# A change to a kernel

A Trainium2 kernel in raw Bass. Each change is traced through the code before it is run; then its result is given, and at the end why.

## The kernel

This version passes the check below.

~~~python
from contextlib import ExitStack
from math import sqrt
import concourse.bass as bass
from concourse import mybir
def gnn_pair_kernel(nc, x, adj, W1, b1, W2, b2, gamma, beta, Ww, Wb, aw, ab, out):
    F32 = mybir.dt.float32
    ALU = mybir.AluOpType
    ACT = mybir.ActivationFunctionType
    B, S, H = x.shape
    K = W2.shape[0]
    EPS = 1e-5
    UNIT = 8
    UNITS = S // UNIT
    QUART = 4
    QUARTS = S // QUART
    QPU = UNIT // QUART
    HRING = 4
    YRING = 4
    GROUPS, GROUP = 4, 32
    LAST = S - 1
    PEEL, LOOP_END, BODY = 6, B - 2, 8
    CHUNK = 4
    CHUNKS = GROUP // CHUNK
    POOL_WEIGHTS_UNIT, POOL_RESIDUAL_UNIT = 5, 6
    SUM_AT = {u: c for c, u in enumerate((4, 6, 7, 9, 10, 12, 13, 15))}
    ctx = ExitStack()
    with ctx:
        def sb(name, shape):
            return ctx.enter_context(nc.sbuf_tensor(name, shape, F32))
        def ps(name, shape):
            return ctx.enter_context(nc.psum_tensor(name, shape, F32))
        def sem(name):
            return ctx.enter_context(nc.semaphore(name))
        w1a, w1b = sb("w1a", [H, K]), sb("w1b", [H, K])
        w2, w2T = sb("w2", [K, K]), sb("w2T", [K, K])
        b1c, b2col, gcol = sb("b1c", [K, 1]), sb("b2col", [K, 1]), sb("gcol", [K, 1])
        beta_rows = sb("beta_rows", [S, K])
        ww, wbc = sb("ww", [K, K]), sb("wbc", [K, 1])
        a1c, a2c, abc = sb("a1c", [K, 1]), sb("a2c", [K, 1]), sb("abc", [S, 1])
        ident, ones = sb("ident", [S, S]), sb("ones", [S, S])
        house, centre = sb("house", [K, K]), sb("centre", [K, K])
        basis, basis_half = sb("basis", [K, K]), sb("basis_half", [K, K])
        b2c, b2c_rep = sb("b2c", [K, 1]), sb("b2c_rep", [K, S])
        gdiag = sb("gdiag", [K, K])
        a1rep, a2rep, wbrep, a12 = sb("a1rep", [K, S]), sb("a2rep", [K, S]), sb("wbrep", [K, S]), sb("a12", [K, 1])
        w_pair = sb("w_pair", [K, K])
        w_back = sb("w_back", [K, K])
        v1row, v2row = sb("v1row", [S, K]), sb("v2row", [S, K])
        score_c = sb("score_c", [S, 1])
        bnorm = sb("bnorm", [S, 1])
        epsc = sb("epsc", [S, 1])
        x_in, adj_in = sb("x_in", [S, 2, H]), sb("adj_in", [S, 2, S])
        x_res, adj_res = sb("x_res", [S, 2, H]), sb("adj_res", [S, 2, S])
        adj_sum, beta_part, x_beta = sb("adj_sum", [S, 1]), sb("beta_part", [S, H]), sb("x_beta", [S, H])
        s_ij, e_ij, s_terms = sb("s_ij", [S, 2]), sb("e_ij", [S, 2]), sb("s_terms", [S, 2, K])
        x1s = sb("x1s", [S, K + 1])
        vsum, vmean = sb("vsum", [S, 2]), sb("vmean", [S, 2])
        xT = sb("xT", [H, S])
        adjT, adjS = sb("adjT", [S, 2, S]), sb("adjS", [S, 2, S])
        aT, bT = sb("aT", [K, 2, S]), sb("bT", [K, 2, S])
        h = sb("h", [K, HRING, UNIT, S])
        y = sb("y", [S, 2, S, K])
        squares = ctx.enter_context(nc.sbuf_tensor("squares", [S, YRING, QUART, K], mybir.dt.bfloat16))
        q = sb("q", [S, 2, S])
        ln_v = sb("ln_v", [S, S])
        rstd = sb("rstd", [S, S])
        wz = sb("wz", [S, GROUPS, CHUNKS, GROUP])
        part = sb("part", [S, CHUNK])
        o_sb, oT_sb = sb("o_sb", [S, K]), sb("oT_sb", [K, S])
        x1e = sb("x1e", [S, K + 1])
        st1, mv1, ln1, rs1 = sb("st1", [S, 6]), sb("mv1", [S, 2]), sb("ln1", [S, 1]), sb("rs1", [S, 1])
        rz = sb("rz", [S, 1])
        st2, mv2, ln2, rs2 = sb("st2", [S, 6]), sb("mv2", [S, 2]), sb("ln2", [S, 1]), sb("rs2", [S, 1])
        x_out = sb("x_out", [S, K])
        y_ps = [ps(f"y_ps{n}", [S, QUART, K]) for n in range(YRING)]
        agg_ps = ps("agg_ps", [S, 512])
        prep_ps = ps("prep_ps", [S, 4, 128])
        tail_ps = ps("tail_ps", [S, 4, 128])
        att_ps = ps("att_ps", [S, 512])
        v = tail_ps[:, 2, :]
        x1p = att_ps[:, 2 * K:3 * K]
        z_e, z_r = att_ps[:, K + 1:K + 2], att_ps[:, K + 2:K + 3]
        x2p = att_ps[:, 3 * K:4 * K]
        s_w, s_w1 = sem("weights_loaded"), sem("first_layer_weights_loaded")
        s_const = sem("constants_built")
        s_setup_pe = sem("setup_products")
        s_setup_dve = sem("setup_vector_steps")
        s_ready = sem("setup_done")
        s_two, s_zero, s_part = sem("twos_preset"), sem("wz_zeroed"), sem("parts_marked")
        x_loaded, adj_loaded, xres_loaded, stored = (
            [sem(f"{n}_{p}") for p in range(2)] for n in ("x_loaded", "adj_loaded", "xres_loaded", "out_stored"))
        xT_ps_s, adjT_ps_s, adjT_sb_s = sem("xT_in_psum"), sem("adjT_in_psum"), sem("adjT_in_sbuf")
        ab_ps_s, ab_sb_s = sem("ab_in_psum"), sem("ab_in_sbuf")
        u_ready, h_ready = sem("preact_ready"), sem("h_ready")
        y_in_psum, y_stored, q_done = sem("y_in_psum"), sem("y_stored"), sem("q_done")
        v_ready, ln_v_ready, rstd_ready, w_ready, adjS_ready = sem("v_ready"), sem("ln_v_ready"), sem("rstd_ready"), sem("w_ready"), sem("adjS_ready")
        agg_done, o_part, o_stored, oT_ps_s, oT_sb_s, f_ps_s = sem("agg_done"), sem("o_part"), sem("o_stored"), sem("oT_in_psum"), sem("oT_in_sbuf"), sem("f_in_psum")
        x1p_ready, st1_ready, mv1_ready, ln1_ready, rs1_ready = sem("x1p_ready"), sem("st1_ready"), sem("mv1_ready"), sem("ln1_ready"), sem("rs1_ready")
        x1_ready, e_ready, x1s_ready, att_done = sem("x1_ready"), sem("exp_ready"), sem("x1s_ready"), sem("attention_in_psum")
        z_e_ready, z_r_ready = sem("row_sum_scaled"), sem("row_sum_inverted")
        rz_ready, x2p_ready, st2_ready, mv2_ready, ln2_ready, rs2_ready = sem("rz_ready"), sem("x2p_ready"), sem("st2_ready"), sem("mv2_ready"), sem("ln2_ready"), sem("rs2_ready")
        adj_sum_ready, beta_part_ready, x_beta_ready, sj_ready, si_ready = (
            sem(n) for n in ("adj_sum_ready", "beta_part_ready", "x_beta_ready", "sj_ready", "si_ready"))
        s_passed = sem("statistics_wait_passed")
        out_ready = sem("out_ready")
        def run_slots(engine, slot):
            for t in range(PEEL):
                slot(t, t // 2, t % 2, True, True, t >= 1, t >= 2, min(t, 4))
            with engine.Fori(0, (LOOP_END - PEEL) // BODY) as turn:
                for s in range(PEEL, PEEL + BODY):
                    slot(turn * BODY + s, turn * (BODY // 2) + s // 2, s % 2, True, True, True, True, 4)
            for t in range(LOOP_END, B + 2):
                slot(t, t // 2, t % 2, t < B, t + 1 < B, t <= B, True, 4)
        def nth16(half, p, off):
            return (half + (p + off) // 2 + 1) * 16
        block = ctx.enter_context(nc.Block())
        @block.sync
        def _(sp):
            for b in range(2):
                sp.dma_start(x_in[:, b, :], x[b]).then_inc(x_loaded[b], 16)
                sp.dma_start(adj_in[:, b, :], adj[b]).then_inc(adj_loaded[b], 16)
                if b == 0:
                    sp.dma_start(w1a[:], W1[0:H, :]).then_inc(s_w1, 16)
                    sp.dma_start(w1b[:], W1[H:2 * H, :]).then_inc(s_w1, 16)
                    sp.dma_start(b1c[:], b1.rearrange("(p o) -> p o", o=1)).then_inc(s_w1, 16)
            def slot(t, half, p, pairs, prep, gather, tail, early):
                if pairs and not (isinstance(t, int) and t + 2 >= B):
                    sp.wait_ge(xT_ps_s, t + 1)
                    sp.dma_start(x_in[:, p, :], x[bass.ds(t + 2, 1)].rearrange("o s h -> (o s) h")).then_inc(x_loaded[p], 16)
                    sp.wait_ge(adjT_ps_s, t + 1)
                    sp.dma_start(adj_in[:, p, :], adj[bass.ds(t + 2, 1)].rearrange("o s h -> (o s) h")).then_inc(adj_loaded[p], 16)
                if gather:
                    if early >= 3:
                        sp.wait_ge(x_beta_ready, t - 2)
                    sp.dma_start(x_res[:, 1 - p, :], x[bass.ds(t - 1, 1)].rearrange("o s h -> (o s) h")).then_inc(xres_loaded[1 - p], 16)
                    sp.dma_start(adj_res[:, 1 - p, :], adj[bass.ds(t - 1, 1)].rearrange("o s h -> (o s) h")).then_inc(xres_loaded[1 - p], 16)
                if tail:
                    sp.wait_ge(out_ready, t - 1)
                    sp.dma_start(out[bass.ds(t - 2, 1)].rearrange("o s h -> (o s) h"), x_out[:]).then_inc(stored[p], 16)
            run_slots(sp, slot)
            for p in range(2):
                sp.wait_ge(stored[p], 16 * (B // 2))
        @block.gpsimd
        def _(pool):
            nc.gpsimd.memset(ident[:], 0.0).then_inc(s_const, 1)
            nc.gpsimd.memset(house[:], -1.0 / (K - sqrt(K))).then_inc(s_const, 1)
            nc.gpsimd.memset(ones[:], 1.0).then_inc(s_const, 1)
            pool.wait_ge(s_const, 3)
            nc.gpsimd.affine_select(out=ident[:], in_=ident[:], compare_op=ALU.not_equal, fill=1.0, base=0,
                                    pattern=[[-1, S]], channel_multiplier=1).then_inc(s_const, 1)
            nc.gpsimd.affine_select(out=house[:], in_=house[:], compare_op=ALU.not_equal, fill=1.0 / sqrt(K),
                                    base=-(K - 1), pattern=[[0, K]], channel_multiplier=1).then_inc(s_const, 1)
            nc.gpsimd.memset(epsc[:], EPS).then_inc(s_const, 1)
            def pair_weights(t, p, early):
                pool.wait_ge(rstd_ready, t)
                pool.wait_ge(adjT_sb_s, t)
                if early >= 2:
                    pool.wait_ge(agg_done, (t - 1) * CHUNKS)
                else:
                    pool.wait_ge(s_zero, 1)
                if early >= 3:
                    pool.wait_ge(att_done, t - 2)
                flat = wz[:]
                columns = bass.AP(flat.tensor, flat.offset,
                                  [list(flat.ap[0]), [CHUNKS * GROUP, GROUPS], [GROUP + CHUNK, CHUNKS], [1, CHUNK]])
                nc.gpsimd.tensor_tensor(columns, adjT[:, 1 - p, :].rearrange("j (g c s) -> j g c s", g=GROUPS, s=CHUNK),
                                        rstd[:].rearrange("j (c s g) -> j g c s", g=GROUPS, s=CHUNK), ALU.mult).then_inc(w_ready, 1)
                nc.gpsimd.tensor_copy(adjS[:, 1 - p, :], adjT[:, 1 - p, :]).then_inc(adjS_ready, 1)
            def slot(t, half, p, pairs, prep, gather, tail, early):
                for u in range(UNITS):
                    if gather and u == POOL_WEIGHTS_UNIT:
                        pair_weights(t, p, early)
                    if tail and u == POOL_RESIDUAL_UNIT:
                        pool.wait_ge(beta_part_ready, t - 1)
                        pool.wait_ge(xres_loaded[p], nth16(half, p, -2) * 2)
                        nc.gpsimd.tensor_tensor(x_beta[:], beta_part[:], x_res[:, p, :], ALU.add).then_inc(x_beta_ready, 1)
                    if not pairs:
                        continue
                    if early == 0 and u == HRING:
                        nc.gpsimd.memset(wz[:], 0.0).then_inc(s_zero, 1)
                    if u == 0:
                        pool.wait_ge(ab_sb_s, t + 1)
                    if not (early == 0 and u < HRING):
                        pool.wait_ge(y_in_psum, t * QUARTS + (u - HRING + 1) * QPU)
                    shape = [K, QPU, GROUPS, S]
                    a_now = aT[:, p, :].rearrange("k (g r) -> k r g", g=GROUPS)[:, u * QPU:(u + 1) * QPU, :]
                    nc.gpsimd.tensor_tensor(
                        h[:, u % HRING].rearrange("k (r g) s -> k r g s", g=GROUPS),
                        bT[:, p, :].unsqueeze(1).unsqueeze(1).broadcast_to(shape),
                        a_now.unsqueeze(3).broadcast_to(shape), ALU.add).then_inc(u_ready, 1)
            run_slots(pool, slot)
        @block.scalar
        def _(act):
            def copy(dst, src):
                return nc.scalar.activation(dst, src, ACT.Copy)
            def prep_copies(b, early):
                act.wait_ge(adjT_ps_s, b + 1)
                if early >= 1:
                    act.wait_ge(ab_ps_s, b)
                copy(xT[:], prep_ps[:, 0, :])
                if early >= 2:
                    act.wait_ge(w_ready, b - 1)
                    act.wait_ge(adjS_ready, b - 1)
            def relu(t, u):
                act.wait_ge(u_ready, t * UNITS + u + 1)
                nc.scalar.activation(h[:, u % HRING], h[:, u % HRING], ACT.Relu).then_inc(h_ready, 1)
            col = lambda a: a.rearrange("(p o) -> p o", o=1)
            act.dma_start(b2col[:], col(b2)).then_inc(s_w, 16)
            act.dma_start(w2[:], W2[:, :]).then_inc(s_w, 16)
            act.dma_start(gcol[:], col(gamma)).then_inc(s_w, 16)
            act.dma_start(ww[:], Ww[:, :]).then_inc(s_w, 16)
            act.dma_start(wbc[:], col(Wb)).then_inc(s_w, 16)
            act.dma_start(a1c[:], col(aw[0:K])).then_inc(s_w, 16)
            act.dma_start(a2c[:], col(aw[K:2 * K])).then_inc(s_w, 16)
            act.dma_start(abc[:], ab.broadcast_to([S, 1])).then_inc(s_w, 16)
            act.dma_start(beta_rows[:], beta.rearrange("(o k) -> o k", o=1).broadcast_to([S, K])).then_inc(s_w, 16)
            nc.scalar.preload_act_table_set("natural_log_exp_and_others")
            prep_copies(0, 0)
            copy(adjT[:, 0, :], prep_ps[:, 1, :]).then_inc(adjT_sb_s, 1)
            for u in range(2):
                relu(0, u)
            def slot(t, half, p, pairs, prep, gather, tail, early):
                for u in range(UNITS):
                    if pairs:
                        ahead = u + 2
                        if ahead < UNITS:
                            relu(t, ahead)
                        elif prep:
                            relu(t + 1, ahead - UNITS)
                    if gather and u == 1:
                        act.wait_ge(v_ready, t)
                        nc.scalar.activation(ln_v[:], v, ACT.Ln, bias=epsc[:, 0:1], scale=1.0 / K).then_inc(ln_v_ready, 1)
                        act.wait_ge(ln_v_ready, t)
                        if early >= 2:
                            act.wait_ge(w_ready, t - 1)
                        nc.scalar.activation(rstd[:], ln_v[:], ACT.Exp, scale=-0.5).then_inc(rstd_ready, 1)
                    if tail and u == 2:
                        act.wait_ge(adj_sum_ready, t - 1)
                        if early >= 3:
                            act.wait_ge(x_beta_ready, t - 2)
                        nc.scalar.activation(beta_part[:], beta_rows[:], ACT.Identity, scale=adj_sum[:, 0:1]).then_inc(beta_part_ready, 1)
                    if tail and u == 3:
                        act.wait_ge(oT_ps_s, t - 1)
                        if early >= 3:
                            act.wait_ge(f_ps_s, t - 2)
                        copy(oT_sb[:], tail_ps[:, 0, :]).then_inc(oT_sb_s, 1)
                    if tail and u == 7:
                        act.wait_ge(mv1_ready, t - 1)
                        nc.scalar.activation(ln1[:], mv1[:, 1:2], ACT.Ln, bias=epsc[:, 0:1]).then_inc(ln1_ready, 1)
                        act.wait_ge(ln1_ready, t - 1)
                        nc.scalar.activation(rs1[:], ln1[:], ACT.Exp, scale=-0.5).then_inc(rs1_ready, 1)
                    if prep and u == 7:
                        prep_copies(t + 1, early + 1)
                        copy(adjT[:, 1 - p, :], prep_ps[:, 1, :]).then_inc(adjT_sb_s, 1)
                    if tail and u == 9:
                        act.wait_ge(si_ready, t - 1)
                        act.wait_ge(sj_ready, t - 1)
                        if early >= 3:
                            act.wait_ge(rz_ready, t - 2)
                        nc.scalar.activation(e_ij[:], s_ij[:], ACT.Exp).then_inc(e_ready, 1)
                        act.wait_ge(e_ready, t - 1)
                        act.wait_ge(x1_ready, t - 1)
                        nc.scalar.activation(x1s[:], x1e[:], ACT.Identity, scale=e_ij[:, 1:2]).then_inc(x1s_ready, 1)
                    if tail and u == 14:
                        act.wait_ge(mv2_ready, t - 1)
                        nc.scalar.activation(ln2[:], mv2[:, 1:2], ACT.Ln, bias=epsc[:, 0:1]).then_inc(ln2_ready, 1)
                        act.wait_ge(ln2_ready, t - 1)
                        nc.scalar.activation(rs2[:], ln2[:], ACT.Exp, scale=-0.5).then_inc(rs2_ready, 1)
                    if pairs:
                        for k in range(u * QPU, (u + 1) * QPU):
                            if k == 0 and early >= 2:
                                act.wait_ge(agg_done, (t - 1) * CHUNKS)
                            if k == 0 and early == 0:
                                act.wait_ge(s_two, 2)
                            act.wait_ge(y_in_psum, t * QUARTS + k + 1)
                            copy(y[:, p, k * QUART:(k + 1) * QUART, 0:LAST],
                                 y_ps[k % YRING][:, :, 0:LAST]).then_inc(y_stored, 1)
            run_slots(act, slot)
        @block.vector
        def _(dve):
            def project(b, p):
                dve.wait_ge(ab_ps_s, b + 1)
                nc.vector.tensor_copy(aT[:, p, :], prep_ps[:, 2, :])
                nc.vector.tensor_scalar(bT[:, p, :], prep_ps[:, 3, :], b1c[:, 0:1], None, ALU.add).then_inc(ab_sb_s, 1)
            for p in range(2):
                nc.vector.memset(y[:, p, :, LAST:S], 2.0).then_inc(s_two, 1)
            nc.vector.memset(x1e[:], 1.0).then_inc(s_setup_dve, 1)
            dve.wait_ge(s_const, 6)
            nc.vector.reduce_sum(part[:], ident[:].rearrange("p (c s) -> p s c", s=CHUNK), axis=mybir.AxisListType.X).then_inc(s_part, 1)
            nc.vector.tensor_scalar(centre[:], ident[:], -1.0 / K, None, ALU.add).then_inc(s_setup_dve, 1)
            nc.vector.tensor_tensor(basis[:], house[:], ident[:], ALU.add).then_inc(s_setup_dve, 1)
            dve.wait_ge(s_w, 16 * 9)
            nc.vector.tensor_scalar(gdiag[:], ident[:], gcol[:, 0:1], None, ALU.mult).then_inc(s_setup_dve, 1)
            nc.vector.tensor_scalar(a1rep[:], ones[:], a1c[:, 0:1], None, ALU.mult).then_inc(s_setup_dve, 1)
            nc.vector.tensor_scalar(a2rep[:], ones[:], a2c[:, 0:1], None, ALU.mult).then_inc(s_setup_dve, 1)
            nc.vector.tensor_scalar(wbrep[:], ones[:], wbc[:, 0:1], None, ALU.mult).then_inc(s_setup_dve, 1)
            nc.vector.tensor_tensor(a12[:], a1c[:], a2c[:], ALU.add).then_inc(s_setup_dve, 1)
            dve.wait_ge(s_setup_pe, 5)
            dve.wait_ge(s_setup_dve, 8)
            nc.vector.tensor_copy(b2c[:], att_ps[:, 0:1]).then_inc(s_setup_dve, 1)
            nc.vector.tensor_copy(basis[:, LAST:S], att_ps[:, 0:1]).then_inc(s_setup_dve, 1)
            dve.wait_ge(s_setup_dve, 10)
            nc.vector.tensor_scalar(b2c_rep[:], ones[:], b2c[:, 0:1], None, ALU.mult).then_inc(s_setup_dve, 1)
            nc.vector.tensor_copy(basis_half[:, 0:LAST], basis[:, 0:LAST]).then_inc(s_setup_dve, 1)
            nc.vector.tensor_scalar(basis_half[:, LAST:S], basis[:, LAST:S], 0.5, None, ALU.mult).then_inc(s_setup_dve, 1)
            nc.vector.tensor_copy(w2T[:], tail_ps[:, 0, :]).then_inc(s_setup_dve, 1)
            dve.wait_ge(s_w1, 16 * 3)
            project(0, 0)
            nc.vector.reduce_sum(vsum[:], tail_ps[:, 1:3, :], axis=mybir.AxisListType.X).then_inc(s_setup_dve, 1)
            dve.wait_ge(s_setup_dve, 15)
            nc.vector.tensor_scalar(vmean[:], vsum[:], 1.0 / K, None, ALU.mult).then_inc(s_setup_dve, 1)
            dve.wait_ge(s_setup_dve, 16)
            nc.vector.tensor_scalar(v1row[:], tail_ps[:, 1, :], vmean[:, 0:1], None, ALU.subtract).then_inc(s_ready, 1)
            nc.vector.tensor_scalar(v2row[:], tail_ps[:, 2, :], vmean[:, 1:2], None, ALU.subtract).then_inc(s_ready, 1)
            nc.vector.tensor_tensor(score_c[:], tail_ps[:, 3, 0:1], abc[:], ALU.add).then_inc(s_ready, 1)
            dve.wait_ge(s_setup_pe, 8)
            nc.vector.tensor_copy(bnorm[:], att_ps[:, 1:2]).then_inc(s_ready, 1)
            nc.vector.tensor_copy(w_pair[:], agg_ps[:, 0:K]).then_inc(s_ready, 1)
            nc.vector.tensor_copy(w_back[:], agg_ps[:, K:2 * K]).then_inc(s_ready, 1)
            dve.wait_ge(s_ready, 6)
            dve.wait_ge(s_part, 1)
            def slot(t, half, p, pairs, prep, gather, tail, early):
                for u, e in ((u, e) for u in range(UNITS) for e in range(2 * QPU)):
                    if gather and (u, e) == (0, 0):
                        dve.wait_ge(q_done, t * QUARTS)
                        if early >= 2:
                            dve.wait_ge(ln_v_ready, t - 1)
                        nc.vector.tensor_scalar(v, q[:, 1 - p, :], bnorm[:, 0:1], 0.0, ALU.add, ALU.max).then_inc(v_ready, 1)
                    if tail and (u, e) == (1, 0):
                        dve.wait_ge(xres_loaded[p], nth16(half, p, -2) * 2)
                        if early >= 3:
                            dve.wait_ge(beta_part_ready, t - 2)
                        nc.vector.reduce_sum(adj_sum[:], adj_res[:, p, :], axis=mybir.AxisListType.X).then_inc(adj_sum_ready, 1)
                    if tail and (u, e) == (0, 0):
                        dve.wait_ge(agg_done, (t - 1) * CHUNKS)
                        if early >= 3:
                            dve.wait_ge(oT_ps_s, t - 2)
                        nc.vector.tensor_scalar(o_sb[:], agg_ps[:, 0:K], part[:, 0:1], None, ALU.mult).then_inc(o_part, 1)
                    if tail and u == 0 and 1 <= e < CHUNK:
                        dve.wait_ge(o_part, (t - 2) * (CHUNK - 1) + e)
                        nc.vector.scalar_tensor_tensor(out=o_sb[:], in0=agg_ps[:, e * K:(e + 1) * K], scalar=part[:, e:e + 1],
                                                       in1=o_sb[:], op0=ALU.mult, op1=ALU.add).then_inc(
                                                           o_stored if e == CHUNK - 1 else o_part, 1)
                    if tail and (u, e) == (5, 0):
                        dve.wait_ge(x_beta_ready, t - 1)
                        dve.wait_ge(f_ps_s, t - 1)
                        nc.vector.tensor_tensor(x1p, tail_ps[:, 1, :], x_beta[:], ALU.add).then_inc(x1p_ready, 1)
                    if tail and (u, e) == (5, 1):
                        dve.wait_ge(x1p_ready, t - 1)
                        nc.vector.bn_stats(st1[:], x1p).then_inc(st1_ready, 1)
                    if tail and (u, e) == (5, 2):
                        dve.wait_ge(st1_ready, t - 1)
                        dve.sem_inc(s_passed, 1)
                        nc.vector.bn_aggr(mv1[:], st1[:]).then_inc(mv1_ready, 1)
                    if tail and (u, e) == (7, 0):
                        dve.wait_ge(rs1_ready, t - 1)
                        nc.vector.tensor_scalar(x1e[:, 0:K], x1p, mv1[:, 0:1], rs1[:, 0:1], ALU.subtract, ALU.mult).then_inc(x1_ready, 1)
                    if tail and (u, e) == (7, 1):
                        nc.vector.tensor_tensor_reduce(out=s_terms[:, 1, :], in0=x1p, in1=v1row[:], scale=rs1[:, 0:1], scalar=0.0,
                                                       op0=ALU.mult, op1=ALU.add, accum_out=s_ij[:, 0:1]).then_inc(si_ready, 1)
                    if tail and (u, e) == (7, 2):
                        nc.vector.tensor_tensor_reduce(out=s_terms[:, 0, :], in0=x1p, in1=v2row[:], scale=rs1[:, 0:1], scalar=score_c[:, 0:1],
                                                       op0=ALU.mult, op1=ALU.add, accum_out=s_ij[:, 1:2]).then_inc(sj_ready, 1)
                    if prep and (u, e) == (9, 0):
                        if early >= 1:
                            dve.wait_ge(u_ready, t * UNITS)
                        project(t + 1, 1 - p)
                    if tail and (u, e) == (11, 0):
                        dve.wait_ge(att_done, t - 1)
                        dve.wait_ge(e_ready, t - 1)
                        nc.vector.tensor_scalar(z_e, att_ps[:, K:K + 1], e_ij[:, 0:1], None, ALU.mult).then_inc(z_e_ready, 1)
                    if tail and (u, e) == (11, 1):
                        dve.wait_ge(z_e_ready, t - 1)
                        nc.vector.reciprocal(z_r, z_e).then_inc(z_r_ready, 1)
                    if tail and (u, e) == (11, 2):
                        dve.wait_ge(z_r_ready, t - 1)
                        nc.vector.tensor_scalar(rz[:], z_r, e_ij[:, 0:1], None, ALU.mult).then_inc(rz_ready, 1)
                    if tail and (u, e) == (11, 3):
                        dve.wait_ge(rz_ready, t - 1)
                        dve.wait_ge(x1_ready, t - 1)
                        nc.vector.scalar_tensor_tensor(out=x2p, in0=att_ps[:, 0:K], scalar=rz[:, 0:1], in1=x1e[:, 0:K],
                                                       op0=ALU.mult, op1=ALU.add).then_inc(x2p_ready, 1)
                    if tail and (u, e) == (12, 0):
                        dve.wait_ge(x2p_ready, t - 1)
                        nc.vector.bn_stats(st2[:], x2p).then_inc(st2_ready, 1)
                    if tail and (u, e) == (12, 1):
                        dve.wait_ge(st2_ready, t - 1)
                        dve.sem_inc(s_passed, 1)
                        nc.vector.bn_aggr(mv2[:], st2[:]).then_inc(mv2_ready, 1)
                    if tail and (u, e) == (14, 0):
                        dve.wait_ge(rs2_ready, t - 1)
                        if early >= 3:
                            dve.wait_ge(stored[1 - p], nth16(half, p, -3))
                        nc.vector.tensor_scalar(x_out[:], x2p, mv2[:, 0:1], rs2[:, 0:1], ALU.subtract, ALU.mult).then_inc(out_ready, 1)
                    if pairs:
                        k = u * QPU + e // 2
                        if e % 2 == 0:
                            dve.wait_ge(y_stored, t * QUARTS + k + 1)
                        for n in range(e % 2 * 2, e % 2 * 2 + 2):
                            i = k * QUART + n
                            last = nc.vector.tensor_tensor_reduce(
                                out=squares[:, k % YRING, n, :], in0=y_ps[k % YRING][:, n, :], in1=y[:, p, i, :],
                                scale=1.0, scalar=0.0, op0=ALU.mult, op1=ALU.add, accum_out=q[:, p, i:i + 1])
                        if e % 2 == 1:
                            last.then_inc(q_done, 1)
            run_slots(dve, slot)
        @block.tensor
        def _(pe):
            def mm(dst, lhsT, rhs):
                for g in range(GROUPS):
                    cols = slice(g * GROUP, (g + 1) * GROUP)
                    last = nc.tensor.matmul(dst[cols], lhsT[:, cols], rhs, start=True, stop=True, tile_position=(0, g * GROUP))
                return last
            def prep_transposes(b, p, loads, later):
                pe.wait_ge(x_loaded[p], loads)
                if later:
                    pe.wait_ge(ab_sb_s, b)
                mm(prep_ps[:, 0, :], x_in[:, p, :], ident[:]).then_inc(xT_ps_s, 1)
                pe.wait_ge(adj_loaded[p], loads)
                mm(prep_ps[:, 1, :], adj_in[:, p, :], ident[:]).then_inc(adjT_ps_s, 1)
            def prep_products(b):
                pe.wait_ge(adjT_sb_s, b + 1)
                mm(prep_ps[:, 2, :], w1a[:], xT[:])
                mm(prep_ps[:, 3, :], w1b[:], xT[:]).then_inc(ab_ps_s, 1)
            pe.wait_ge(s_const, 6)
            prep_transposes(0, 0, 16, False)
            pe.wait_ge(s_w, 16 * 9)
            pe.wait_ge(s_setup_dve, 8)
            mm(att_ps[:, 0:1], centre[:], b2col[:]).then_inc(s_setup_pe, 1)
            mm(tail_ps[:, 0, :], w2[:], ident[:]).then_inc(s_setup_pe, 1)
            mm(tail_ps[:, 1, :], a1rep[:], ww[:]).then_inc(s_setup_pe, 1)
            mm(tail_ps[:, 2, :], a2rep[:], ww[:]).then_inc(s_setup_pe, 1)
            mm(tail_ps[:, 3, 0:1], wbrep[:], a12[:]).then_inc(s_setup_pe, 1)
            pe.wait_ge(s_w1, 16 * 3)
            prep_products(0)
            pe.wait_ge(s_setup_dve, 14)
            mm(att_ps[:, 1:2], b2c_rep[:], b2c[:]).then_inc(s_setup_pe, 1)
            mm(agg_ps[:, 0:K], w2T[:], basis[:]).then_inc(s_setup_pe, 1)
            mm(agg_ps[:, K:2 * K], basis_half[:], gdiag[:]).then_inc(s_setup_pe, 1)
            pe.wait_ge(s_ready, 6)
            def weighted_sums(b_parity, chunk):
                y_chunk = y[:, b_parity, chunk * CHUNK * GROUPS:(chunk + 1) * CHUNK * GROUPS, :].rearrange(
                    "j (r g) m -> j r g m", g=GROUPS)
                for g in range(GROUPS):
                    last = nc.tensor.matmul(agg_ps[g * GROUP:(g + 1) * GROUP, :], wz[:, g, chunk, :], y_chunk[:, :, g, :],
                                            start=(chunk == 0), stop=(chunk == CHUNKS - 1), tile_position=(0, g * GROUP))
                last.then_inc(agg_done, 1)
            def slot(t, half, p, pairs, prep, gather, tail, early):
                for u in range(UNITS):
                    if tail and u == 3:
                        pe.wait_ge(o_stored, t - 1)
                        if gather:
                            pe.wait_ge(ln_v_ready, t)
                        mm(tail_ps[:, 0, :], o_sb[:], ident[:]).then_inc(oT_ps_s, 1)
                    if tail and u == 5:
                        pe.wait_ge(oT_sb_s, t - 1)
                        mm(tail_ps[:, 1, :], oT_sb[:], w_back[:]).then_inc(f_ps_s, 1)
                    if prep and u == 5:
                        prep_transposes(t + 1, 1 - p, nth16(half, p, 1), True)
                    if prep and u == 9:
                        prep_products(t + 1)
                    if tail and u == 11:
                        pe.wait_ge(x1s_ready, t - 1)
                        pe.wait_ge(adjS_ready, t - 1)
                        mm(att_ps[:, 0:K + 1], adjS[:, p, :], x1s[:]).then_inc(att_done, 1)
                    if pairs:
                        pe.wait_ge(h_ready, t * UNITS + u + 1)
                        for k in range(u * QPU, (u + 1) * QPU):
                            if not (early == 0 and k < YRING):
                                pe.wait_ge(q_done, t * QUARTS + k - YRING + 1)
                            for n in range(QUART):
                                last = mm(y_ps[k % YRING][:, n, :], h[:, u % HRING, (k % QPU) * QUART + n, :], w_pair[:])
                            last.then_inc(y_in_psum, 1)
                    if gather and u in SUM_AT:
                        if SUM_AT[u] == 0:
                            pe.wait_ge(w_ready, t)
                            if early >= 2:
                                pe.wait_ge(o_stored, t - 1)
                        weighted_sums(1 - p, SUM_AT[u])
            run_slots(pe, slot)
_INS = ["x", "adj", "L0_gnn_W1", "L0_gnn_b1", "L0_gnn_W2", "L0_gnn_b2", "L0_gnn_gamma", "L0_gnn_beta",
        "L1_gnn_W_w", "L1_gnn_W_b", "L1_gnn_a_w", "L1_gnn_a_b"]
def kernel(**inputs):
    import numpy as _np
    import concourse.bacc as _bacc
    from concourse import mybir as _mybir
    from concourse.bass_utils import run_bass_kernel_spmd as _run
    nc = _bacc.Bacc("TRN2", target_bir_lowering=False, num_devices=1)
    arrays, args = {}, []
    for name in _INS:
        a = _np.ascontiguousarray(inputs[name])
        if a.ndim == 0:
            a = a.reshape(1, 1)
        arrays[f"in_{name}_dram"] = a
        args.append(nc.dram_tensor(f"in_{name}_dram", a.shape, _mybir.dt.from_np(a.dtype), kind="ExternalInput").ap())
    out = nc.dram_tensor("out_dram", inputs["x"].shape, _mybir.dt.float32, kind="ExternalOutput").ap()
    gnn_pair_kernel(nc, *args, out)
    r = _run(nc, [arrays], core_ids=[0])
    return r.results[0]["out_dram"]
~~~

## The check

Each version is built for the chip and then run in the instruction-level simulator with its race detector on. The run must end, and the outputs must be finite and agree with the reference within bounds. A version can fail by a data race, a semaphore race, a deadlock, NaN or inf, wrong values, a read of memory that it has not written, or a refusal by the build. The simulator fills memory that was never written with NaN and refuses most reads of bytes that still belong to an earlier tile.

## Change 1, to the kernel above

~~~diff
--- before.py
+++ after.py
@@ -15,10 +15,10 @@
     QUARTS = S // QUART
     QPU = UNIT // QUART
     HRING = 4
-    YRING = 4
+    YRING = 5
     GROUPS, GROUP = 4, 32
     LAST = S - 1
-    PEEL, LOOP_END, BODY = 6, B - 2, 8
+    PEEL, LOOP_END, BODY = 12, B - 2, 10
     CHUNK = 4
     CHUNKS = GROUP // CHUNK
     POOL_WEIGHTS_UNIT, POOL_RESIDUAL_UNIT = 5, 6
@@ -74,8 +74,7 @@
         x_out = sb("x_out", [S, K])
         y_ps = [ps(f"y_ps{n}", [S, QUART, K]) for n in range(YRING)]
         agg_ps = ps("agg_ps", [S, 512])
-        prep_ps = ps("prep_ps", [S, 4, 128])
-        tail_ps = ps("tail_ps", [S, 4, 128])
+        prep_ps = tail_ps = ps("prep_ps", [S, 4, 128])
         att_ps = ps("att_ps", [S, 512])
         v = tail_ps[:, 2, :]
         x1p = att_ps[:, 2 * K:3 * K]
@@ -105,12 +104,12 @@
         out_ready = sem("out_ready")
         def run_slots(engine, slot):
             for t in range(PEEL):
-                slot(t, t // 2, t % 2, True, True, t >= 1, t >= 2, min(t, 4))
+                slot(t, t // 2, t % 2, True, True, t >= 1, t >= 2, min(t, 4), t * QUARTS % YRING)
             with engine.Fori(0, (LOOP_END - PEEL) // BODY) as turn:
                 for s in range(PEEL, PEEL + BODY):
-                    slot(turn * BODY + s, turn * (BODY // 2) + s // 2, s % 2, True, True, True, True, 4)
+                    slot(turn * BODY + s, turn * (BODY // 2) + s // 2, s % 2, True, True, True, True, 4, s * QUARTS % YRING)
             for t in range(LOOP_END, B + 2):
-                slot(t, t // 2, t % 2, t < B, t + 1 < B, t <= B, True, 4)
+                slot(t, t // 2, t % 2, t < B, t + 1 < B, t <= B, True, 4, t * QUARTS % YRING)
         def nth16(half, p, off):
             return (half + (p + off) // 2 + 1) * 16
         block = ctx.enter_context(nc.Block())
@@ -123,7 +122,7 @@
                     sp.dma_start(w1a[:], W1[0:H, :]).then_inc(s_w1, 16)
                     sp.dma_start(w1b[:], W1[H:2 * H, :]).then_inc(s_w1, 16)
                     sp.dma_start(b1c[:], b1.rearrange("(p o) -> p o", o=1)).then_inc(s_w1, 16)
-            def slot(t, half, p, pairs, prep, gather, tail, early):
+            def slot(t, half, p, pairs, prep, gather, tail, early, first_bank):
                 if pairs and not (isinstance(t, int) and t + 2 >= B):
                     sp.wait_ge(xT_ps_s, t + 1)
                     sp.dma_start(x_in[:, p, :], x[bass.ds(t + 2, 1)].rearrange("o s h -> (o s) h")).then_inc(x_loaded[p], 16)
@@ -166,7 +165,7 @@
                 nc.gpsimd.tensor_tensor(columns, adjT[:, 1 - p, :].rearrange("j (g c s) -> j g c s", g=GROUPS, s=CHUNK),
                                         rstd[:].rearrange("j (c s g) -> j g c s", g=GROUPS, s=CHUNK), ALU.mult).then_inc(w_ready, 1)
                 nc.gpsimd.tensor_copy(adjS[:, 1 - p, :], adjT[:, 1 - p, :]).then_inc(adjS_ready, 1)
-            def slot(t, half, p, pairs, prep, gather, tail, early):
+            def slot(t, half, p, pairs, prep, gather, tail, early, first_bank):
                 for u in range(UNITS):
                     if gather and u == POOL_WEIGHTS_UNIT:
                         pair_weights(t, p, early)
@@ -219,7 +218,7 @@
             copy(adjT[:, 0, :], prep_ps[:, 1, :]).then_inc(adjT_sb_s, 1)
             for u in range(2):
                 relu(0, u)
-            def slot(t, half, p, pairs, prep, gather, tail, early):
+            def slot(t, half, p, pairs, prep, gather, tail, early, first_bank):
                 for u in range(UNITS):
                     if pairs:
                         ahead = u + 2
@@ -249,7 +248,7 @@
                         nc.scalar.activation(ln1[:], mv1[:, 1:2], ACT.Ln, bias=epsc[:, 0:1]).then_inc(ln1_ready, 1)
                         act.wait_ge(ln1_ready, t - 1)
                         nc.scalar.activation(rs1[:], ln1[:], ACT.Exp, scale=-0.5).then_inc(rs1_ready, 1)
-                    if prep and u == 7:
+                    if prep and u == 9:
                         prep_copies(t + 1, early + 1)
                         copy(adjT[:, 1 - p, :], prep_ps[:, 1, :]).then_inc(adjT_sb_s, 1)
                     if tail and u == 9:
@@ -274,7 +273,7 @@
                                 act.wait_ge(s_two, 2)
                             act.wait_ge(y_in_psum, t * QUARTS + k + 1)
                             copy(y[:, p, k * QUART:(k + 1) * QUART, 0:LAST],
-                                 y_ps[k % YRING][:, :, 0:LAST]).then_inc(y_stored, 1)
+                                 y_ps[(first_bank + k) % YRING][:, :, 0:LAST]).then_inc(y_stored, 1)
             run_slots(act, slot)
         @block.vector
         def _(dve):
@@ -319,7 +318,7 @@
             nc.vector.tensor_copy(w_back[:], agg_ps[:, K:2 * K]).then_inc(s_ready, 1)
             dve.wait_ge(s_ready, 6)
             dve.wait_ge(s_part, 1)
-            def slot(t, half, p, pairs, prep, gather, tail, early):
+            def slot(t, half, p, pairs, prep, gather, tail, early, first_bank):
                 for u, e in ((u, e) for u in range(UNITS) for e in range(2 * QPU)):
                     if gather and (u, e) == (0, 0):
                         dve.wait_ge(q_done, t * QUARTS)
@@ -361,7 +360,7 @@
                     if tail and (u, e) == (7, 2):
                         nc.vector.tensor_tensor_reduce(out=s_terms[:, 0, :], in0=x1p, in1=v2row[:], scale=rs1[:, 0:1], scalar=score_c[:, 0:1],
                                                        op0=ALU.mult, op1=ALU.add, accum_out=s_ij[:, 1:2]).then_inc(sj_ready, 1)
-                    if prep and (u, e) == (9, 0):
+                    if prep and (u, e) == (11, 0):
                         if early >= 1:
                             dve.wait_ge(u_ready, t * UNITS)
                         project(t + 1, 1 - p)
@@ -399,7 +398,7 @@
                         for n in range(e % 2 * 2, e % 2 * 2 + 2):
                             i = k * QUART + n
                             last = nc.vector.tensor_tensor_reduce(
-                                out=squares[:, k % YRING, n, :], in0=y_ps[k % YRING][:, n, :], in1=y[:, p, i, :],
+                                out=squares[:, (first_bank + k) % YRING, n, :], in0=y_ps[(first_bank + k) % YRING][:, n, :], in1=y[:, p, i, :],
                                 scale=1.0, scalar=0.0, op0=ALU.mult, op1=ALU.add, accum_out=q[:, p, i:i + 1])
                         if e % 2 == 1:
                             last.then_inc(q_done, 1)
@@ -445,7 +444,7 @@
                     last = nc.tensor.matmul(agg_ps[g * GROUP:(g + 1) * GROUP, :], wz[:, g, chunk, :], y_chunk[:, :, g, :],
                                             start=(chunk == 0), stop=(chunk == CHUNKS - 1), tile_position=(0, g * GROUP))
                 last.then_inc(agg_done, 1)
-            def slot(t, half, p, pairs, prep, gather, tail, early):
+            def slot(t, half, p, pairs, prep, gather, tail, early, first_bank):
                 for u in range(UNITS):
                     if tail and u == 3:
                         pe.wait_ge(o_stored, t - 1)
@@ -455,9 +454,11 @@
                     if tail and u == 5:
                         pe.wait_ge(oT_sb_s, t - 1)
                         mm(tail_ps[:, 1, :], oT_sb[:], w_back[:]).then_inc(f_ps_s, 1)
-                    if prep and u == 5:
+                    if prep and u == 7:
+                        if tail:
+                            pe.wait_ge(x1p_ready, t - 1)
                         prep_transposes(t + 1, 1 - p, nth16(half, p, 1), True)
-                    if prep and u == 9:
+                    if prep and u == 11:
                         prep_products(t + 1)
                     if tail and u == 11:
                         pe.wait_ge(x1s_ready, t - 1)
@@ -469,7 +470,7 @@
                             if not (early == 0 and k < YRING):
                                 pe.wait_ge(q_done, t * QUARTS + k - YRING + 1)
                             for n in range(QUART):
-                                last = mm(y_ps[k % YRING][:, n, :], h[:, u % HRING, (k % QPU) * QUART + n, :], w_pair[:])
+                                last = mm(y_ps[(first_bank + k) % YRING][:, n, :], h[:, u % HRING, (k % QPU) * QUART + n, :], w_pair[:])
                             last.then_inc(y_in_psum, 1)
                     if gather and u in SUM_AT:
                         if SUM_AT[u] == 0:
~~~

### Trace

1. The hunks, in order:
- `YRING` 4 to 5, `PEEL` 6 to 12, `BODY` 8 to 10: the number of `y_ps` banks, the `squares` ring, and the loop split.
- `prep_ps = tail_ps = ps("prep_ps", ...)`: one PSUM tensor under two names, with its four 128-column parts shared by preparation, setup and tail.
- `run_slots` passes a ninth argument, `first_bank`, and every `slot` signature takes it.
- ACT: `prep_copies(t + 1, ...)` moves from u=7 to u=9.
- ACT, DVE and PE: `y_ps` and `squares` are indexed by `(first_bank + k) % YRING`.
- DVE: `project` moves from (9, 0) to (11, 0).
- PE: `prep_transposes` moves from u=5 to u=7 with a new wait on `x1p_ready`; `prep_products` moves from u=9 to u=11.

2. PSUM space. The slices `basis[:, LAST:S]` and `w_pair` fit S = K = 128. Each `y_ps` is 4*128*4 = 2048 bytes, one bank. Five of these plus `agg_ps`, `prep_ps` and `att_ps` make 8 banks, exactly what the Trainium skill's PSUM page gives per partition. `squares` grows by 4*128*2 = 1024 bytes per partition, which is small. Space closes.

3. The ring index. QUARTS = 32, so the global quart is t*32 + k and its bank is that number modulo 5. At t=1, `first_bank` is 32 % 5 = 2; at t=12 it is 384 % 5 = 4. One loop turn advances 10*32 = 320 quarts, divisible by 5, so the static `s * QUARTS % YRING` holds on every turn. PE waits for `q_done` at t*32 + k - 4, meaning that quart t*32 + k - 5, the last user of the bank, is finished. At t=0, k=0..4 use fresh banks and skip the wait. PEEL and BODY are even, so parity holds. B is not printed; B = 64 gives (62-12)/10 = 5 whole turns, and (62-6)/8 = 7 before. The ring closes for such a B.

4. The shared bank in a steady slot, t=4. DVE writes `v` in part 2 at (0, 0). Part 2 last held `prep_products(4)`, which DVE itself read in `project` during slot 3 after waiting on `ab_ps_s`; `early >= 2` adds a wait on `ln_v_ready`. PE writes oT into part 0 at u=3 after `pe.wait_ge(ln_v_ready, t)`. Part 0's earlier reader, the xT copy, precedes the adjT copy that PE awaited through `adjT_sb_s`. ACT copies oT after `oT_ps_s`, and PE writes f into part 1 after `oT_sb_s`. DVE reads f at (5, 0) and increments `x1p_ready`. PE's transposes at u=7 follow `pe.wait_ge(x1p_ready, t - 1)`. The products at u=11 follow `adjT_sb_s`. The steady chain closes.

5. Slot t=1 has gather but no tail, so the new wait is absent. Can the transposes at u=7 meet ACT's Ln read of `v`? Before u=7 PE has waited for `h_ready` of unit 6. ACT issues that relu at its u=4, after the u=1 block, which contains `act.wait_ge(ln_v_ready, t)`. The Ln read has therefore finished. Closed.

6. Could the moved waits form a cycle? PE at u=7 needs `x1p_ready` from DVE (5, 0), which needs `x_beta_ready` from Pool at u=6. Pool there has waited for `y_in_psum` only through unit 2 of this slot, and DVE for `y_stored` through unit 4. PE has already issued units 0 to 6. ACT's u=9 copies need the transposes from PE's u=7, and PE's u=11 needs those copies; ACT by then needs `y_in_psum` only through unit 8 and `u_ready` of unit 11, which Pool gives after unit 8. No cycle appears.

7. The setup uses both names too, and no hunk touches it. PE runs `prep_transposes(0, 0, 16, False)`, writing parts 0 and 1. ACT runs `prep_copies(0, 0)`: it waits on `adjT_ps_s` >= 1, does `copy(xT[:], prep_ps[:, 0, :])`, then copies part 1 into `adjT` and increments `adjT_sb_s`. PE meanwhile proceeds to `pe.wait_ge(s_w, 16 * 9)`, `pe.wait_ge(s_setup_dve, 8)`, `mm(att_ps[:, 0:1], ...)`, then `mm(tail_ps[:, 0, :], w2[:], ident[:])` and `mm(tail_ps[:, 1, :], a1rep[:], ww[:])`.

Does anything hold those writes until ACT has read? `s_w` comes from DMAs that ACT issued before its copies; their completion says nothing about the later copies. `s_setup_dve` 8 comes from DVE steps that wait on `s_const` and `s_w`. `adjT_sb_s` is first awaited by PE inside `prep_products(0)`, after all four tail products. PE's write of parts 0 and 1 and ACT's reads of them are therefore unordered. With separate tensors these were different banks; now they are the same bytes. This is a race on the printed lines.

8. Further in setup, PE writes v1, v2 and the score into parts 1, 2 and 3, then `prep_products(0)` writes parts 2 and 3 on the same in-order queue. `s_setup_pe` reaches 5 before those products, and DVE's `tensor_copy(w2T[:], tail_ps[:, 0, :])` needs only that and DVE steps. PE's products can thus write the bank while DVE reads it, a pairing that the Trainium skill's PSUM page says raises a collision on one bank and quadrant even at disjoint columns.

9. Values fail as well. DVE waits for `ab_ps_s` in `project(0, 0)` before `reduce_sum(vsum[:], tail_ps[:, 1:3, :])`, so part 2 then holds W1a's product for batch 0 instead of v2. `v2row` and `score_c` take a and b data on every schedule, and the attention scores of every batch would differ. These reads are ordered, so they are wrong numbers rather than another race.

10. Weighing. The loop body was rearranged consistently, and the ring and bank count close. The setup was left on the assumption of two banks. The unordered pair in step 7 is met first, during setup and before any output exists, and it is missing its order whatever the timing. The clobbered `v2row` of step 9 is certain but shows only when outputs are compared. The forecast is a data race on the merged bank, with wrong values behind it.

Verdict before the run: it fails with a data race (chance of passing: 2 in 100).

### Result

The version failed with a data race.

~~~text
PsumBankConflict: PSUM bank conflict (core 0): PE WRITE(prep_ps) and the earlier Activation READ(prep_ps) both use PSUM bank 6, partitions 0-31, and nothing orders them: the earlier instruction is Activation instruction #11 and engine PE is only synchronized with Activation instructions through #0.
Prior Instruction I-1797 : ACT Activation out=[dt.float32@adjT_set:[[256, 128], [1, 128]]] in=[dt.float32@prep_ps_set+128:[[512, 128], [1, 128]], 0, 1, 0] func=ActivationFunctionType.Copy  update:S[adjT_in_sbuf]++1
Current Instruction I-11860 :  PE Matmult out=[dt.float32@prep_ps_set:[[512, 32], [1, 128]]] in=[dt.float32@ident_set:[[128, 128], [1, 128]], dt.float32@w2_set:[[128, 128], [1, 32]]] start_tensor_calc=True stop_tensor_calc=True tile_size=(128, 32) tile_position=(0, 0) 
~~~

## Trying a fix

Step 7 found this: PE writes `w2T`'s product over `prep_ps` while Activation #11, the `adjT` copy, is unordered; PE knows Activation only through #0. PE needs `adjT_sb_s` first. Steps 8 and 9 require `prep_products(0)` and `project(0, 0)` after all setup reads, counted by `s_ready`.

~~~diff
--- before.py
+++ after.py
@@ -304,6 +304,4 @@
             nc.vector.tensor_scalar(basis_half[:, LAST:S], basis[:, LAST:S], 0.5, None, ALU.mult).then_inc(s_setup_dve, 1)
             nc.vector.tensor_copy(w2T[:], tail_ps[:, 0, :]).then_inc(s_setup_dve, 1)
-            dve.wait_ge(s_w1, 16 * 3)
-            project(0, 0)
             nc.vector.reduce_sum(vsum[:], tail_ps[:, 1:3, :], axis=mybir.AxisListType.X).then_inc(s_setup_dve, 1)
             dve.wait_ge(s_setup_dve, 15)
@@ -319,4 +317,6 @@
             dve.wait_ge(s_ready, 6)
             dve.wait_ge(s_part, 1)
+            dve.wait_ge(s_w1, 16 * 3)
+            project(0, 0)
             def slot(t, half, p, pairs, prep, gather, tail, early, first_bank):
                 for u, e in ((u, e) for u in range(UNITS) for e in range(2 * QPU)):
@@ -427,10 +427,9 @@
             pe.wait_ge(s_setup_dve, 8)
             mm(att_ps[:, 0:1], centre[:], b2col[:]).then_inc(s_setup_pe, 1)
+            pe.wait_ge(adjT_sb_s, 1)
             mm(tail_ps[:, 0, :], w2[:], ident[:]).then_inc(s_setup_pe, 1)
             mm(tail_ps[:, 1, :], a1rep[:], ww[:]).then_inc(s_setup_pe, 1)
             mm(tail_ps[:, 2, :], a2rep[:], ww[:]).then_inc(s_setup_pe, 1)
             mm(tail_ps[:, 3, 0:1], wbrep[:], a12[:]).then_inc(s_setup_pe, 1)
-            pe.wait_ge(s_w1, 16 * 3)
-            prep_products(0)
             pe.wait_ge(s_setup_dve, 14)
             mm(att_ps[:, 1:2], b2c_rep[:], b2c[:]).then_inc(s_setup_pe, 1)
@@ -438,4 +437,6 @@
             mm(agg_ps[:, K:2 * K], basis_half[:], gdiag[:]).then_inc(s_setup_pe, 1)
             pe.wait_ge(s_ready, 6)
+            pe.wait_ge(s_w1, 16 * 3)
+            prep_products(0)
             def weighted_sums(b_parity, chunk):
                 y_chunk = y[:, b_parity, chunk * CHUNK * GROUPS:(chunk + 1) * CHUNK * GROUPS, :].rearrange(
~~~

The first setup product now follows both ACT copies. `prep_products(0)` follows `s_ready` 6, after DVE has read w2T, v1, v2 and the score, so neither race nor clobber remains. DVE reaches 6 without `ab_ps_s`, so the move makes no cycle, and no semaphore count changes. In slot 0 the transposes still wait for `ab_sb_s` 1. The remaining risk is a hidden conflict in the rearranged slots; their bank order closes when traced. Chance of passing: 90 in 100.

The patched version passed the check.

The pass confirms the setup order and the merged bank in the simulator; it was not run on a chip. The patch cures the fault. "The first setup product now follows both ACT copies" is false: `mm(att_ps[:, 0:1], centre[:], b2col[:])` precedes the new wait; the first on the shared bank follows it. `s_ready` 3 would already cover the setup reads of this bank; 6 asks for more than the bank needs. No hunk was tested alone.

## Why change 1 failed

The deciding rule, in the message and on the Trainium skill's PSUM page, goes by bank and quadrant, so the different columns of the two accesses do not help. Before the change, the separate `tail_ps` tensor protected these lines.

A chip would be harmed (not run): a collision is possible, and in any case `prep_products(0)` overwrites parts 2 and 3 before DVE reads them for `v2row` and `score_c`.

The trace in hindsight. Step 7 decided it, and the message confirmed its missing order.

Step 6 has two false counts. "only through unit 2": before its residual at u=6, Pool's last such wait is at u=5, (5-4+1)*2 = 4 quarts, units 0 and 1. "after unit 8": unit 11 waits for (11-4+1)*2 = 16 quarts, through unit 7. Both true values are looser, so its finding stands.

The patched version's pass settles, for the simulator, the steady chain, the ring, the slot 1 doubt and the absence of a deadlock. Steps 8 and 9 name real further faults in the failing code, not reached by its run; the patched version has neither. B was a guess in step 3.

To carry over. When two PSUM tensors are merged into one bank, recheck the setup code as well as the loop: every pair of engines on that bank and quadrant needs an order even at disjoint columns, and each value must be read before the other name's writer replaces it.
